# A change to a kernel

A Trainium2 kernel in Tile for eight cores. Each change is traced through the code before it is run; then its result is given, and at the end why.

## The inputs

From the reference program:

~~~python
kernel_name = 'mk_conv_preact_d4_conv_nhwc256_4b056c'
~~~

The reference program's inputs, by name, type and shape, before any split over the cores:

~~~text
x: bfloat16 [16, 64, 64, 256]
L0_conv_embeddings: bfloat16 [256, 1024]
L1_conv_Wf: bfloat16 [256, 32]
L1_conv_bf: bfloat16 [32]
L1_conv_Wg: bfloat16 [256, 32]
L1_conv_bg: bfloat16 [32]
L1_conv_Wh: bfloat16 [256, 256]
L1_conv_bh: bfloat16 [256]
L2_conv_w1: bfloat16 [256]
L2_conv_b1: bfloat16 [1]
L2_conv_w2: bfloat16 [256]
L2_conv_b2: bfloat16 [1]
L2_conv_w3: bfloat16 [256]
L2_conv_b3: bfloat16 [1]
L3_conv_w_qkv: bfloat16 [256, 384]
L3_conv_w_out: bfloat16 [128, 256]
L3_conv_b_out: bfloat16 [256]
L3_conv_gamma: bfloat16 [256]
L3_conv_beta: bfloat16 [256]
~~~

## The kernel

This version passes the check below.

~~~python
from concourse import bass, mybir
from concourse.libnrt import get_dma_mask_from_physical, logical_to_physical_core_id, PhysicalAddress, TRN2_NUM_CORES_PER_NODE
from concourse.masks import make_identity
F32 = mybir.dt.float32
BF = mybir.dt.bfloat16
U32 = mybir.dt.uint32
ALU = mybir.AluOpType
ACT = mybir.ActivationFunctionType
AX = mybir.AxisListType
NSM = 2
NG = 8
NT = 4
NK = NG * NT
T = 512
C = 256
KC = 1024
WARM = 48
GROUPS = [list(range(8))]
def input_shard_spec():
    return {"x": (("core_a", "core_b", "hbm"), None, None, None)}
def block_diagonal(nc, mask, size):
    nc.gpsimd.memset(mask, 0.0)
    pattern = [[-size, 128 // size], [0, size]]
    nc.gpsimd.affine_select(out=mask, in_=mask, compare_op=ALU.is_gt, fill=1.0, base=1 - size, pattern=pattern,
                            channel_multiplier=1)
    nc.gpsimd.affine_select(out=mask, in_=mask, compare_op=ALU.is_ge, fill=0.0, base=0, pattern=pattern,
                            channel_multiplier=1)
def kernel(tc, ins, outs):
    nc = tc.nc
    V, S, G, PE = nc.vector, nc.scalar, nc.gpsimd, nc.tensor
    out = outs[0]
    with (
        tc.sbuf_pool(name="const", bufs=1) as cp,
        tc.sbuf_pool(name="work", bufs=2) as wp,
        tc.psum_pool(name="pss", bufs=2) as pss,
        tc.psum_pool(name="psm", bufs=3) as psm,
        tc.psum_pool(name="psf", bufs=1) as psf,
        tc.tile_pool(name="dram", bufs=1, space=bass.MemoryType.DRAM) as dp,
        tc.manual_schedule(engines={mybir.EngineType.PE, mybir.EngineType.Activation, mybir.EngineType.DVE, mybir.EngineType.Pool}),
    ):
        def mm(shape, dt=F32):
            return psm.tile(shape, dt, name="mm", tag="mm")
        emb = cp.tile([128, 2, KC], BF, name="emb")
        xs = []
        for s in range(NSM):
            xs.append([cp.tile([128, NT, C], BF, name=f"x{s}_{g}") for g in range(NG)])
        def load(s, gs):
            xin = ins["x"][s].rearrange("a b c -> (a b) c").rearrange("(g t p) c -> g p t c", p=128, t=NT)
            for g in gs:
                nc.sync.dma_start(out=xs[s][g][:], in_=xin[g])
        nc.scalar.dma_start(out=emb[:], in_=ins["L0_conv_embeddings"].rearrange("(k p) n -> p k n", p=128))
        load(0, range(NG))
        onesb = cp.tile([128, 128], BF, name="onesb")
        V.memset(onesb[:], 1.0)
        halff = cp.tile([128, 128], F32, name="halff")
        V.memset(halff[:], -0.5)
        mhalf = cp.tile([128, 16], F32, name="mhalf")
        V.memset(mhalf[:], -0.5)
        ident = cp.tile([128, 128], BF, name="ident")
        make_identity(nc, ident[:])
        bd8 = cp.tile([128, 128], F32, name="bd8")
        block_diagonal(nc, bd8[:], 8)
        bgrp = cp.tile([128, 128], F32, name="bgrp")
        G.tensor_scalar(bgrp[:], bd8[:], 1.0 / (8 * 4096), None, ALU.mult)
        def copy(eng, o, i):
            if eng == "v":
                V.tensor_copy(o, i)
            else:
                S.copy(o, i)
        def new_sg():
            return wp.tile([128, NG, 4], F32, name="sg", bufs=3)
        def square(xt, eng, early=False):
            sq = wp.tile([128, NT, C], BF, name="e", bufs=3) if early else wp.tile([128, NT, C], BF, name="sq", bufs=2)
            if eng == "s":
                S.activation(sq[:], xt[:], ACT.Square)
            else:
                (V if eng == "v" else G).tensor_tensor(sq[:], xt[:], xt[:], ALU.mult)
            return sq
        def sums(sg, g, xt, sq, ceng="v"):
            st = mm([128, 2, 2, WARM])
            for k, src in enumerate((xt, sq)):
                for ch in range(2):
                    for t in range(NT):
                        PE.matmul(st[:, ch, k, :], src[:, t, ch * 128:(ch + 1) * 128], onesb[:, 0:WARM],
                                  start=t == 0, stop=t == NT - 1)
            copy(ceng, sg[:, g, :], st[:, :, :, 0:1].rearrange("p b c o -> p (b c o)"))
        nse = cp.tile([128, KC], F32, name="nse")
        tab = dp.tile([KC, C], BF, name="tab")
        def code_norms(h):
            esq = wp.tile([128, 2, 512], F32, name="sc", bufs=3)
            (G if h == 0 else V).tensor_tensor(esq[:], emb[:, :, h * 512:(h + 1) * 512], emb[:, :, h * 512:(h + 1) * 512], ALU.mult)
            yield
            V.tensor_tensor(esq[:, 0, :], esq[:, 0, :], esq[:, 1, :], ALU.add)
            yield
            ps = mm([128, 512])
            PE.matmul(ps[:], halff[:], esq[:, 0, :], start=True, stop=True)
            yield
            S.copy(nse[:, h * 512:(h + 1) * 512], ps[:])
            yield
        def code_table():
            tabs = wp.tile([128, 8, C], BF, name="sc", bufs=3)
            for kb in range(0, 8, 2):
                ps = mm([128, 2, C], BF)
                for k in range(2):
                    for ch in range(2):
                        PE.transpose(ps[:, k, ch * 128:(ch + 1) * 128], emb[:, ch, (kb + k) * 128:(kb + k + 1) * 128], ident[:])
                S.copy(tabs[:, kb:kb + 2, :], ps[:])
            nc.sync.dma_start(out=tab[:, :].rearrange("(k p) c -> p k c", p=128), in_=tabs[:])
        sg0 = new_sg()
        norms = [code_norms(h) for h in range(2)]
        next(norms[0])
        sq0 = {}
        for g in range(NG + 1):
            if g < NG:
                sq0[g] = square(xs[0][g], "vs"[g % 2])
            if g >= 1:
                sums(sg0, g - 1, xs[0][g - 1], sq0.pop(g - 1))
            if g in (3, 5, 6, 7):
                next(norms[0], None)
            if g in (2, 3, 6, 7):
                next(norms[1], None)
        wfg = cp.tile([128, 2, 64], BF, name="wfg")
        wh0 = wp.tile([128, NT, C], BF, name="h", bufs=3)
        w3 = cp.tile([128, 2, 3], BF, name="w3")
        wqkv = cp.tile([128, 2, 384], BF, name="wqkv")
        wout = cp.tile([128, C], BF, name="wout")
        bfg = cp.tile([64, 1], BF, name="bfg")
        bhb = cp.tile([128, C], BF, name="bhb")
        b3 = cp.tile([128, 3], BF, name="b3")
        gam = cp.tile([128, C], BF, name="gam")
        bet = cp.tile([128, C], BF, name="bet")
        brow0 = cp.tile([1, C], BF, name="brow0")
        wh = cp.tile([128, 2, C], BF, name="wh")
        bh = cp.tile([128, 2, C], F32, name="bh")
        b3f = cp.tile([128, 3], F32, name="b3f")
        bfgf = cp.tile([64, 1], F32, name="bfgf")
        wcat = cp.tile([128, 2 * C], BF, name="wcat")
        wmean = cp.tile([128, 1], F32, name="wmean")
        brow = cp.tile([1, 2 * C], BF, name="brow")
        btmp = cp.tile([1, C], F32, name="btmp")
        bmean = cp.tile([1, 1], F32, name="bmean")
        identf = cp.tile([128, 128], F32, name="identf")
        onesf = cp.tile([128, 128], F32, name="onesf")
        bd32 = cp.tile([128, 128], F32, name="bd32")
        attn = [cp.tile([128, NT, 128], BF, name=f"attn{i}") for i in range(2)]
        zcol = [cp.tile([128, NK, 128], BF, name=f"zcol{i}") for i in range(2)]
        vext = [cp.tile([128, NT, 130], BF, name=f"vext{i}") for i in range(2)]
        def load_weights():
            with nc.allow_non_contiguous_dma(reason="small weight vectors"):
                q = nc.sync
                q.dma_start(out=wfg[:, :, 0:32], in_=ins["L1_conv_Wf"].rearrange("(k p) n -> p k n", p=128))
                q.dma_start(out=wfg[:, :, 32:64], in_=ins["L1_conv_Wg"].rearrange("(k p) n -> p k n", p=128))
                q.dma_start(out=wh0[:, 0:2, :], in_=ins["L1_conv_Wh"].rearrange("(k p) n -> p k n", p=128))
                q.dma_start(out=wqkv[:], in_=ins["L3_conv_w_qkv"].rearrange("(k p) n -> p k n", p=128))
                q.dma_start(out=wout[:], in_=ins["L3_conv_w_out"][:, :])
                for i in range(3):
                    q.dma_start(out=w3[:, :, i:i + 1], in_=ins[f"L2_conv_w{i + 1}"].rearrange("(k p o) -> p k o", p=128, o=1))
                    q.dma_start(out=b3[:, i:i + 1], in_=ins[f"L2_conv_b{i + 1}"].rearrange("(o n) -> o n", o=1).to_broadcast([128, 1]))
                q.dma_start(out=bfg[0:32, :], in_=ins["L1_conv_bf"].rearrange("(n o) -> n o", o=1))
                q.dma_start(out=bfg[32:64, :], in_=ins["L1_conv_bg"].rearrange("(n o) -> n o", o=1))
                for t, n in ((bhb, "L1_conv_bh"), (gam, "L3_conv_gamma"), (bet, "L3_conv_beta")):
                    q.dma_start(out=t[:], in_=ins[n].rearrange("(o n) -> o n", o=1).to_broadcast([128, C]))
                q.dma_start(out=brow0[:], in_=ins["L3_conv_b_out"].rearrange("(o n) -> o n", o=1))
        def pool_consts():
            for a in zcol + attn:
                G.memset(a[:], 0.0)
            for a in vext:
                G.memset(a[:, :, 128:130], 1.0)
            make_identity(nc, identf[:])
            G.memset(onesf[:], 1.0)
            block_diagonal(nc, bd32[:], 32)
            G.tensor_scalar(bd32[:], bd32[:], 32.0 ** -0.5, None, ALU.mult)
        def weight_consts():
            G.tensor_scalar(wh[:], wh0[:, 0:2, :], 0.5, None, ALU.mult)
            for i in range(2):
                G.tensor_scalar(bh[:, i, :], bhb[:], 0.5, None, ALU.mult)
            G.tensor_copy(b3f[:], b3[:])
            G.tensor_copy(bfgf[:], bfg[:])
            yield
            wtmp = wp.tile([128, C], F32, name="th", bufs=2)
            V.tensor_reduce(wmean[:], wout[:], AX.X, ALU.add)
            V.tensor_scalar(wmean[:], wmean[:], -1.0 / C, None, ALU.mult)
            G.tensor_scalar(wtmp[:], wout[:], wmean[:], None, ALU.add)
            G.tensor_copy(wcat[:, 0:C], wtmp[:])
            G.tensor_tensor(wcat[:, C:], wtmp[:], gam[:], ALU.mult)
            yield
            V.tensor_reduce(bmean[:], brow0[:], AX.X, ALU.add)
            V.tensor_scalar(bmean[:], bmean[:], -1.0 / C, None, ALU.mult)
            G.tensor_scalar(btmp[:], brow0[:], bmean[:], 0.25, ALU.add, ALU.mult)
            G.tensor_copy(brow[:, 0:C], btmp[:])
            G.tensor_tensor(brow[:, C:], btmp[:], gam[0:1, :], ALU.mult)
            yield
        def stat(sg, g, xt, eng, lag, ceng="v", early=False):
            sq = square(xt, eng, early)
            for _ in range(lag):
                yield
            sums(sg, g, xt, sq, ceng)
            yield
        def stat_fin(d, key, sg):
            gp = mm([128, 4])
            sf = wp.tile([128, 4], F32, name="sf")
            V.tensor_reduce(sf[:], sg[:].rearrange("p g k -> p k g"), AX.X, ALU.add)
            PE.matmul(gp[:], bgrp[:], sf[:], start=True, stop=True)
            mv = wp.tile([128, 2, 2], F32, name="mv", bufs=4)
            V.tensor_copy(mv[:].rearrange("p a b -> p (a b)"), gp[:])
            rs = wp.tile([128, 2], F32, name="rs", bufs=4)
            nm = wp.tile([128, 2], F32, name="nm", bufs=4)
            V.tensor_tensor(rs[:], mv[:, :, 0], mv[:, :, 0], ALU.mult)
            V.tensor_tensor(rs[:], mv[:, :, 1], rs[:], ALU.subtract)
            V.tensor_scalar(rs[:], rs[:], 0.0, 1e-5, ALU.max, ALU.add)
            G.tensor_tensor(rs[:], rs[:], mhalf[:, 0:2], ALU.pow)
            yield
            V.scalar_tensor_tensor(nm[:], mv[:, :, 0], -1.0, rs[:], ALU.mult, ALU.mult)
            d[key] = (rs, nm)
            yield
        def normT(xt, rn, eng, hold=None, big=False):
            rs, nm = rn
            ps = pss.tile([128, 2, T], BF, name="sp", tag="sp") if big else mm([128, 2, T], BF)
            for ch in range(2):
                for t in range(NT):
                    PE.transpose(ps[:, ch, t * 128:(t + 1) * 128], xt[:, t, ch * 128:(ch + 1) * 128], ident[:])
            if hold:
                u = wp.tile([128, 2, T], BF, name="uh", bufs=19)
            else:
                u = wp.tile([128, 2, T], BF, name="uT", bufs=2)
            for ch in range(2):
                if eng[ch] == "v":
                    V.tensor_scalar(u[:, ch, :], ps[:, ch, :], rs[:, ch:ch + 1], nm[:, ch:ch + 1], ALU.mult, ALU.add)
                else:
                    S.activation(u[:, ch, :], ps[:, ch, :], ACT.Identity, bias=nm[:, ch:ch + 1], scale=rs[:, ch:ch + 1])
            return u
        def l0_index(d):
            if "pend" in d:
                xt, t, m, sc = d.pop("pend")
                ix = wp.tile([128, 8], U32, name="ix", bufs=4)
                V.max_index(ix[:], m[:, 1:2].to_broadcast([128, 8]), sc[:])
                G.indirect_dma_start(out=xt[:, t, :], out_offset=None, in_=tab[:, :],
                                     in_offset=bass.IndirectOffsetOnAxis(ap=ix[:, 0:1], axis=0), compute_op=ALU.add)
        def l0_chunk(d, xt, g, wide, sq_eng, u_eng):
            if g == 0:
                d["u0"] = normT(xt[0], d["rn0"], u_eng)
                yield
            u = d["u0"]
            for t in range(NT):
                sc = wp.tile([128, KC], F32, name="sc", bufs=3)
                m = wp.tile([128, 2], F32, name="m", bufs=4)
                big = pss.tile([128, 2, T], F32, name="sp", tag="sp") if wide else None
                for h in range(2):
                    ps = big[:, h, :] if wide else mm([128, 512])[:]
                    for ch in range(2):
                        PE.matmul(ps, u[:, ch, t * 128:(t + 1) * 128], emb[:, ch, h * 512:(h + 1) * 512],
                                  start=ch == 0, stop=ch == 1)
                    if not wide:
                        V.tensor_tensor_reduce(sc[:, h * 512:(h + 1) * 512], ps, nse[:, h * 512:(h + 1) * 512], 1.0,
                                               -3.0e38 if h == 0 else m[:, 0:1], ALU.add, ALU.max, accum_out=m[:, h:h + 1])
                    if h == 0:
                        if t == 1 and g < NG - 1:
                            d["u0"] = normT(xt[g + 1], d["rn0"], u_eng)
                        if t == 1 and g > 1:
                            sums(d["s1"], g - 2, xt[g - 2], d["sq1"][g - 2], "s" if wide else "v")
                    yield
                if wide:
                    V.tensor_tensor_reduce(sc[:], big[:].rearrange("p a b -> p (a b)"), nse[:], 1.0, -3.0e38,
                                           ALU.add, ALU.max, accum_out=m[:, 1:2])
                l0_index(d)
                d["pend"] = (xt[g], t, m, sc)
                if t == 2 and g > 0:
                    d["sq1"].append(square(xt[g - 1], sq_eng))
                yield
        def l0_end(d, xt, eng):
            g = NG - 1
            l0_index(d)
            yield
            yield
            yield
            sums(d["s1"], g - 1, xt[g - 1], d["sq1"][g - 1])
            sq = square(xt[g], eng)
            yield
            yield
            yield
            sums(d["s1"], g, xt[g], sq)
            yield
        def l1_chunk(d, xt, g, wide, u_eng, sq_eng):
            u = normT(xt[g], d["rn1"], u_eng, hold=wide)
            yield
            if not wide:
                yield
            fg = wp.tile([32, 2, T], BF, name="fg", bufs=2)
            ps = mm([64, T])
            for ch in range(2):
                PE.matmul(ps[:], wfg[:, ch, :], u[:, ch, :], start=ch == 0, stop=ch == 1)
            S.activation(fg[:, 0, :], ps[0:32, :], ACT.Identity, bias=bfgf[0:32, :])
            V.tensor_scalar(fg[:, 1, :], ps[32:64, :], bfgf[32:64, :], None, ALU.add)
            if not wide:
                yield
            h = wp.tile([128, NT, C], BF, name="h", bufs=3)
            big = pss.tile([128, NT, C], F32, name="sp", tag="sp") if wide else None
            for tp in range(2):
                ps = big[:, 2 * tp:2 * tp + 2, :] if wide else mm([128, 2, C])[:]
                for t in range(2):
                    for ch in range(2):
                        PE.matmul(ps[:, t, :], u[:, ch, (2 * tp + t) * 128:(2 * tp + t + 1) * 128], wh[:, ch, :],
                                  start=ch == 0, stop=ch == 1)
                if not wide:
                    V.tensor_tensor(h[:, 2 * tp:2 * tp + 2, :], ps, bh[:], ALU.add)
                    yield
            if wide:
                V.tensor_tensor(h[:], big[:], bh[:, 0:1, :].to_broadcast([128, NT, C]), ALU.add)
                yield
            sp = mm([128, NT, 64])
            for t in range(NT):
                for r in range(2):
                    o = t * 128 + r * 64
                    PE.matmul(sp[r * 64:(r + 1) * 64, t, :], fg[:, 1, o:o + 64], fg[:, 0, o:o + 64], start=True, stop=True)
            at = attn[g % 2]
            for r in range(2):
                sl = slice(r * 64, (r + 1) * 64)
                th = wp.tile([128, NT, 64], F32, name="th", bufs=2) if r == 0 else th
                S.activation(th[sl], sp[sl, :, :], ACT.Tanh, scale=0.5)
                G.tensor_scalar(at[sl, :, sl], th[sl], 1.0, None, ALU.add)
            yield
            if not wide:
                yield
            big = pss.tile([128, NT, C], F32, name="sp", tag="sp") if wide else None
            for tp in range(2):
                ps = big[:, 2 * tp:2 * tp + 2, :] if wide else mm([128, 2, C])[:]
                for k in range(2):
                    t = 2 * tp + k
                    PE.matmul(ps[:, k, :], at[:, t, :], h[:, t, :], start=True, stop=True)
                if not wide:
                    V.tensor_tensor(xt[g][:, 2 * tp:2 * tp + 2, :], ps, xt[g][:, 2 * tp:2 * tp + 2, :], ALU.add)
                    yield
            if wide:
                V.tensor_tensor(xt[g][:], big[:], xt[g][:], ALU.add)
                yield
            yield from stat(d["s2"], g, xt[g], sq_eng, 2 if wide else 4, early=wide)
        def pr_chunk(d, xt, g, u_eng):
            u = normT(xt[g], d["rn2"], u_eng, hold="u2")
            d["u2"].append(u)
            yield
            pp = mm([128, NT, 4])
            for t in range(NT):
                for ch in range(2):
                    PE.matmul(pp[:, t, 0:3], u[:, ch, t * 128:(t + 1) * 128], w3[:, ch, :], start=ch == 0, stop=ch == 1)
            V.tensor_tensor(d["av"][:, g * NT:(g + 1) * NT, :], pp[:, :, 0:3],
                            b3f[:].unsqueeze(1).to_broadcast([128, NT, 3]), ALU.add)
            yield
        def l2_prep(d, s):
            av = d["av"]
            gm = wp.tile([128, 2], F32, name="gm")
            V.tensor_reduce(gm[:, 0:1], av[:, :, 0], AX.X, ALU.max)
            V.tensor_reduce(gm[:, 1:2], av[:, :, 0], AX.X, ALU.min)
            V.tensor_scalar(gm[:, 1:2], gm[:, 1:2], -1.0, None, ALU.mult)
            ncl = zcol[0]
            V.memset(ncl[:, :, 6:9], 1.0)
            ra = wp.tile([128, NK, 1], F32, name="ra")
            a0 = av[:, :, 0:1]
            V.tensor_copy(ncl[:, :, 0:3], a0.to_broadcast([128, NK, 3]))
            V.tensor_tensor(ra[:], a0, ncl[:, :, 0:1], ALU.subtract)
            V.tensor_copy(ncl[:, :, 3:5], ra[:].to_broadcast([128, NK, 2]))
            V.tensor_tensor(ncl[:, :, 5:6], ra[:], ncl[:, :, 3:4], ALU.subtract)
            yield
            pt = mm([2, 128])
            PE.transpose(pt[:], gm[:], identf[:])
            g4 = wp.tile([2, 1], F32, name="g4")
            V.tensor_reduce(g4[:], pt[:], AX.X, ALU.max)
            d4 = wp.tile([2, 2], F32, name="d4")
            V.tensor_scalar(d4[:], identf[0:2, 0:2], g4[:], None, ALU.mult)
            nr = wp.tile([128, NK, 128], BF, name="nr")
            d["nr"] = nr
            for h in range(4):
                pn = mm([128, 8, 128], BF)
                for j in range(8):
                    PE.transpose(pn[:, j, :], ncl[:, 8 * h + j, :], ident[:])
                copy("sv"[h % 2], nr[:, 8 * h:8 * h + 8, :], pn[:])
                yield
            pb = mm([128, 2])
            PE.matmul(pb[:], onesf[0:2, :], d4[:], start=True, stop=True)
            ex = wp.tile([128, 2], F32, name="ex")
            V.tensor_copy(ex[:], pb[:])
            tcq = wp.tile([128, NK, 2], F32, name="tcq")
            V.tensor_copy(tcq[:, :, 0], av[:, :, 1])
            pm = wp.tile([128, NK], F32, name="pm")
            V.tensor_scalar(pm[:], av[:, :, 1], ex[:, 0:1], -1.0, ALU.mult, ALU.mult)
            V.scalar_tensor_tensor(tcq[:, :, 1], av[:, :, 1], ex[:, 1:2], pm[:], ALU.mult, ALU.min)
            mcl = zcol[1]
            mc6 = mcl[:, :, 0:12].rearrange("p n (k j) -> p n k j", j=6)
            rt = wp.tile([128, NK, 2], F32, name="rt")
            V.tensor_copy(mc6[:, :, :, 0], tcq[:])
            V.tensor_tensor(rt[:], tcq[:], mc6[:, :, :, 0], ALU.subtract)
            V.tensor_copy(mc6[:, :, :, 1], rt[:])
            V.tensor_tensor(mc6[:, :, :, 2], rt[:], mc6[:, :, :, 1], ALU.subtract)
            V.tensor_copy(mcl[:, :, 3:5], mcl[:, :, 0:2])
            V.tensor_copy(mcl[:, :, 5:6], mcl[:, :, 0:1])
            xcf = wp.tile([128, NK * 4 + WARM], BF, name="xc")
            xc = xcf[:, 0:NK * 4].rearrange("p (n k) -> p n k", k=4)
            V.memset(xcf[:, NK * 4:], 0.0)
            V.tensor_copy(xc[:, :, 0:1], av[:, :, 2:3])
            V.tensor_tensor(xc[:, :, 1:2], av[:, :, 2:3], xc[:, :, 0:1], ALU.subtract)
            V.memset(xc[:, :, 2:4], 1.0)
            d["xc"] = xcf
            yield
            d["mr"] = []
            for g in range(NG):
                pq = mm([128, T], BF)
                for t in range(NT):
                    PE.transpose(pq[:, t * 128:(t + 1) * 128], mcl[:, g * NT + t, :], ident[:])
                mr = wp.tile([128, T], BF, name="mr", bufs=11)
                copy("vs"[g % 2] if s == 0 else "v", mr[:], pq[:])
                d["mr"].append(mr)
                if g == 0 or s == 1:
                    yield
            yield
        def l2_sim(d, g, i):
            sp = pss.tile([128, 2, T], F32, name="sp", tag="sp")
            j, jj = divmod(i, 2)
            for k in range(2):
                q = 2 * jj + k
                PE.matmul(sp[:, k, :], d["nr"][:, NT * j + q, :], d["mr"][g][:], start=True, stop=True)
            return sp
        def l2_exp(sp):
            e = wp.tile([128, 2, T], BF, name="e", bufs=3)
            S.activation(e[:], sp[:], ACT.Exp)
            return e
        def l2_red(d, fp, e, i):
            j, jj = divmod(i, 2)
            for k in range(2):
                q = 2 * jj + k
                for mb in range(NT):
                    first = i == 0 and k == 0 and mb == 0
                    last = i == 15 and k == 1 and mb == NT - 1
                    PE.matmul(fp[:, mb, :], e[:, k, mb * 128:(mb + 1) * 128], d["xc"][:, 4 * (NT * j + q):4 * (NT * j + q) + WARM],
                              start=first, stop=last, skip_group_check=True)
        def l2_tail(d, xt, u, g, fs, sq_eng):
            nu = wp.tile([128, NT], F32, name="nu")
            V.tensor_tensor(nu[:], fs[:, :, 0], fs[:, :, 1], ALU.add)
            V.reciprocal(fs[:, :, 2], fs[:, :, 2])
            V.tensor_tensor(nu[:], nu[:], fs[:, :, 2], ALU.mult)
            yield
            gt = wp.tile([128, NT], F32, name="gt")
            S.activation(gt[:], nu[:], ACT.Tanh, scale=0.5)
            yield
            V.tensor_scalar(gt[:], gt[:], 0.5, 0.5, ALU.mult, ALU.add)
            for tp in range(2):
                ps = mm([128, 2, C])
                for k in range(2):
                    t = 2 * tp + k
                    for ch in range(2):
                        PE.matmul(ps[:, k, ch * 128:(ch + 1) * 128], u[:, ch, t * 128:(t + 1) * 128], ident[:],
                                  start=True, stop=True)
                for k in range(2):
                    t = 2 * tp + k
                    V.scalar_tensor_tensor(xt[:, t, :], ps[:, k, :], gt[:, t:t + 1], xt[:, t, :], ALU.mult, ALU.add)
                yield
            yield from stat(d["s3"], g, xt, sq_eng, 7 if sq_eng == "g" else 3)
        def xadd(xt, g):
            G.tensor_tensor(xt[g][:], xt[g][:], bet[:].unsqueeze(1).to_broadcast([128, NT, C]), ALU.add)
        def p1_chunk(d, xt, g, u_eng, wide):
            u = normT(xt[g], d["rn3"], u_eng, hold="u3", big=wide)
            d["u3"].append(u)
            if not wide or g < NG - 2:
                xadd(xt, g)
            yield
            kt = mm([128, T])
            for ch in range(2):
                PE.matmul(kt[:], wqkv[:, ch, 128:256], u[:, ch, :], start=ch == 0, stop=ch == 1)
            V.tensor_reduce(d["kmx"][:, g:g + 1], kt[:], AX.X, ALU.max)
            yield
        def kfin(d):
            km = wp.tile([128, 1], BF, name="km")
            V.tensor_reduce(km[:], d["kmx"][:], AX.X, ALU.max)
            kf = wp.tile([128, 1], F32, name="kf")
            V.tensor_copy(kf[:], km[:])
            nd = wp.tile([128, 128], BF, name="nd")
            V.tensor_scalar(nd[:], ident[:], kf[:], -1.0, ALU.mult, ALU.mult)
            d["nd"] = nd
            yield
        def p2_wide(d, xt, g):
            u, nd, acc = d["u3"][g], d["nd"], d["acc"]
            qk = pss.tile([128, 2, T], F32, name="sp", tag="sp")
            for t in range(NT):
                for ch in range(2):
                    PE.matmul(qk[:, 0, t * 128:(t + 1) * 128], u[:, ch, t * 128:(t + 1) * 128], wqkv[:, ch, 0:128], start=ch == 0, stop=ch == 1)
            for t in range(NT):
                for ch in range(2):
                    PE.matmul(qk[:, 1, t * 128:(t + 1) * 128], u[:, ch, t * 128:(t + 1) * 128], wqkv[:, ch, 128:256], start=ch == 0, stop=False)
                PE.matmul(qk[:, 1, t * 128:(t + 1) * 128], onesb[:], nd[:], start=False, stop=True)
            qp = qk[:, 0, :].rearrange("p (a b) -> p a b", b=32)
            qm = wp.tile([128, NT * 4, 1], F32, name="qm")
            V.tensor_reduce(qm[:, :, 0], qp, AX.X, ALU.max)
            qd = wp.tile([128, NT * 4, 32], F32, name="qd")
            V.tensor_tensor(qd[:], qp, qm[:].to_broadcast([128, NT * 4, 32]), ALU.subtract)
            yield
            vp = mm([128, NT, 128])
            for t in range(NT):
                for ch in range(2):
                    PE.matmul(vp[:, t, :], u[:, ch, t * 128:(t + 1) * 128], wqkv[:, ch, 256:384], start=ch == 0, stop=ch == 1)
            qe = wp.tile([128, NT * 4, 32], BF, name="qe")
            S.activation(qe[:], qd[:], ACT.Exp)
            ke = wp.tile([128, NT, 128], BF, name="ke")
            S.activation(ke[:].rearrange("p t k -> p (t k)"), qk[:, 1, :], ACT.Exp)
            ve = vext[g % 2]
            V.tensor_copy(ve[:, :, 0:128], vp[:])
            qs = wp.tile([128, NT * 4, 1], F32, name="qs")
            V.tensor_reduce(qs[:, :, 0], qe[:], AX.X, ALU.add)
            V.reciprocal(qs[:], qs[:])
            qn = wp.tile([128, NT * 4, 32], BF, name="qn")
            G.tensor_tensor(qn[:], qe[:], qs[:].to_broadcast([128, NT * 4, 32]), ALU.mult)
            yield
            for t in range(NT):
                PE.matmul(acc[:], ke[:, t, :], ve[:, t, 0:129], start=g == 0 and t == 0, stop=g == NG - 1 and t == NT - 1,
                          skip_group_check=True)
            pq = mm([128, T], BF)
            qf = qn[:].rearrange("p (t h) d -> p t (h d)", t=NT)
            for t in range(NT):
                PE.transpose(pq[:, t * 128:(t + 1) * 128], qf[:, t, :], ident[:])
            qt = wp.tile([128, T], BF, name="qt", bufs=NG)
            S.copy(qt[:], pq[:])
            d["qt"].append(qt)
            yield
        def p2_chunk(d, g):
            u, nd, acc = d["u3"][g], d["nd"], d["acc"]
            qp = mm([128, NT * 4, 32])
            for t in range(NT):
                for ch in range(2):
                    PE.matmul(qp[:, 4 * t:4 * t + 4, :], u[:, ch, t * 128:(t + 1) * 128], wqkv[:, ch, 0:128], start=ch == 0, stop=ch == 1)
            qm = wp.tile([128, NT * 4, 1], F32, name="qm")
            V.tensor_reduce(qm[:, :, 0], qp[:], AX.X, ALU.max)
            qd = wp.tile([128, NT * 4, 32], F32, name="qd")
            V.tensor_tensor(qd[:], qp[:], qm[:].to_broadcast([128, NT * 4, 32]), ALU.subtract)
            yield
            yield
            kp = mm([128, NT, 128])
            for t in range(NT):
                for ch in range(2):
                    PE.matmul(kp[:, t, :], u[:, ch, t * 128:(t + 1) * 128], wqkv[:, ch, 128:256], start=ch == 0, stop=False)
                PE.matmul(kp[:, t, :], onesb[:], nd[:], start=False, stop=True)
            qe = wp.tile([128, NT * 4, 32], BF, name="qe")
            S.activation(qe[:], qd[:], ACT.Exp)
            ke = wp.tile([128, NT, 128], BF, name="ke")
            S.activation(ke[:], kp[:], ACT.Exp)
            yield
            vp = mm([128, NT, 128])
            for t in range(NT):
                for ch in range(2):
                    PE.matmul(vp[:, t, :], u[:, ch, t * 128:(t + 1) * 128], wqkv[:, ch, 256:384], start=ch == 0, stop=ch == 1)
            ve = vext[g % 2]
            copy("v", ve[:, :, 0:128], vp[:])
            qs = wp.tile([128, NT * 4, 1], F32, name="qs")
            V.tensor_reduce(qs[:, :, 0], qe[:], AX.X, ALU.add)
            V.reciprocal(qs[:], qs[:])
            qn = wp.tile([128, NT * 4, 32], BF, name="qn")
            G.tensor_tensor(qn[:], qe[:], qs[:].to_broadcast([128, NT * 4, 32]), ALU.mult)
            yield
            yield
            cx = mm([128, 129])
            for t in range(NT):
                PE.matmul(cx[:], ke[:, t, :], ve[:, t, 0:129], start=t == 0, stop=t == NT - 1)
            if g == 0:
                V.tensor_copy(acc[:], cx[:])
            else:
                V.tensor_tensor(acc[:], cx[:], acc[:], ALU.add)
            yield
            pq = mm([128, T], BF)
            qf = qn[:].rearrange("p (t h) d -> p t (h d)", t=NT)
            for t in range(NT):
                PE.transpose(pq[:, t * 128:(t + 1) * 128], qf[:, t, :], ident[:])
            qt = wp.tile([128, T], BF, name="qt", bufs=NG)
            copy("v", qt[:], pq[:])
            d["qt"].append(qt)
            yield
        def l3_mat(d):
            acc = d["acc"]
            rk = wp.tile([128, 1], F32, name="rk")
            V.reciprocal(rk[:], acc[:, 128:129])
            cb = wp.tile([128, 128], BF, name="cb")
            V.scalar_tensor_tensor(cb[:], acc[:, 0:128], rk[:], bd32[:], ALU.mult, ALU.mult)
            yield
            pt = mm([128, 128], BF)
            PE.transpose(pt[:], cb[:], ident[:])
            ct = wp.tile([128, 128], BF, name="ct")
            V.tensor_copy(ct[:], pt[:])
            yield
            pm = mm([128, 2 * C])
            PE.matmul(pm[:], ct[:], wcat[:], start=True, stop=False)
            PE.matmul(pm[:], onesb[0:1, :], brow[:], start=False, stop=True)
            ms = wp.tile([128, 2 * C], BF, name="ms")
            V.tensor_copy(ms[:], pm[:])
            d["ms"] = ms
            yield
        def p3_var(d, g):
            qt, ms = d["qt"][g], d["ms"]
            mva = wp.tile([128, NT, 2], F32, name="mva", bufs=4)
            for tp in range(2):
                ps = mm([128, 2, C])
                for k in range(2):
                    t = 2 * tp + k
                    PE.matmul(ps[:, k, :], qt[:, t * 128:(t + 1) * 128], ms[:, 0:C], start=True, stop=True)
                for k in range(2):
                    t = 2 * tp + k
                    bs = wp.tile([128, 6], F32, name="bs", bufs=4)
                    V.bn_stats(bs[:], ps[:, k, :])
                    V.bn_aggr(mva[:, t, :], bs[:])
                yield
            rl = wp.tile([128, NT], F32, name="rl", bufs=NG + 1)
            V.tensor_scalar(rl[:], mva[:, :, 1], 1e-3, None, ALU.add)
            G.tensor_tensor(rl[:], rl[:], mhalf[:, 0:NT], ALU.pow)
            d["rl"].append(rl)
            yield
        def p3_out(d, xt, s, g):
            qt, ms, rl = d["qt"][g], d["ms"], d["rl"][g]
            for tp in range(2):
                ps = mm([128, 2, C])
                for k in range(2):
                    t = 2 * tp + k
                    PE.matmul(ps[:, k, :], qt[:, t * 128:(t + 1) * 128], ms[:, C:], start=True, stop=True)
                for k in range(2):
                    t = 2 * tp + k
                    V.scalar_tensor_tensor(xt[g][:, t, :], ps[:, k, :], rl[:, t:t + 1], xt[g][:, t, :], ALU.mult, ALU.add)
                yield
            yield
            send(s, g, xt[g][:].rearrange("p t c -> p (t c)"))
            yield
        def wide_var(d, g):
            qt, ms = d["qt"][g], d["ms"]
            big = pss.tile([128, NT, C], F32, name="sp", tag="sp")
            for t in range(NT):
                PE.matmul(big[:, t, :], qt[:, t * 128:(t + 1) * 128], ms[:, 0:C], start=True, stop=True)
            bs = [wp.tile([128, 6], F32, name="bs", bufs=4) for _ in range(NT)]
            for t in range(NT):
                V.bn_stats(bs[t][:], big[:, t, :])
            mva = wp.tile([128, NT, 2], F32, name="mva", bufs=4)
            for t in range(NT):
                V.bn_aggr(mva[:, t, :], bs[t][:])
            rl = wp.tile([128, NT], F32, name="rl", bufs=NG + 1)
            V.tensor_scalar(rl[:], mva[:, :, 1], 1e-3, None, ALU.add)
            G.tensor_tensor(rl[:], rl[:], mhalf[:, 0:NT], ALU.pow)
            d["rl"].append(rl)
        def wide_out(d, xt, s, g):
            qt, ms, rl = d["qt"][g], d["ms"], d["rl"][g]
            ps = [mm([128, 2, C]) for _ in range(2)]
            for t in range(NT):
                PE.matmul(ps[t // 2][:, t % 2, :], qt[:, t * 128:(t + 1) * 128], ms[:, C:], start=True, stop=True)
            y = [wp.tile([128, C], BF, name="y", bufs=3) for _ in range(2)]
            for t in range(2):
                S.activation(y[t][:], ps[0][:, t, :], ACT.Copy, scale=rl[:, t:t + 1])
            for t in range(2, NT):
                V.scalar_tensor_tensor(xt[g][:, t, :], ps[1][:, t - 2, :], rl[:, t:t + 1], xt[g][:, t, :], ALU.mult, ALU.add)
            for t in range(2):
                V.tensor_tensor(xt[g][:, t, :], y[t][:], xt[g][:, t, :], ALU.add)
            send(s, g, xt[g][:].rearrange("p t c -> p (t c)"))
        def send(s, g, ot):
            st = [wp.tile([128, NT * C], BF, name="uh", bufs=19) for _ in range(7)]
            with tc.collective(replica_groups=GROUPS, shared_outs=[t[:] for t in st], sems=1, stream="o", alternate_barrier_sems=True) as cc:
                (recv,) = cc.sems
                for arm in tc.SwitchCoreId([mybir.EngineType.Pool]):
                    r = arm.logical % 8
                    first = (arm.logical - r) % TRN2_NUM_CORES_PER_NODE
                    phys = [logical_to_physical_core_id(first + i, arm.node_id_4, trn_type="TRN2") for i in range(8)]
                    pa = PhysicalAddress.from_phys(phys[0])
                    if r != 0:
                        cc.remote_dma(st[r - 1][:], ot, remote_sem=recv, pid=pa.pnc, routing_id=arm.pa.rid,
                                      dma_engine_mask=get_dma_mask_from_physical(phys[r], phys[0]))
                    else:
                        inc = sum(bin(get_dma_mask_from_physical(p, phys[0])).count("1") for p in phys[1:])
                        cc.wait_entry_barrier(synchronizes=[t[:] for t in st])
                        cc.wait_inc(recv, inc, acquire=[t[:] for t in st])
            with tc.If(nc.sync.partition_id() == 0):
                for r in range(8):
                    dst = out[NSM * r + s].rearrange("a b c -> (a b) c").rearrange("(g t p) c -> g p t c", p=128, t=NT)[g]
                    src = ot if r == 0 else st[r - 1][:]
                    nc.sync.dma_start(out=dst, in_=src.rearrange("p (t c) -> p t c", c=C))
        def stagger(gens, lag):
            gens = list(gens)
            live, nxt, wait = [], 0, 0
            while live or nxt < len(gens):
                if nxt < len(gens) and wait <= 0:
                    live.append(gens[nxt])
                    nxt += 1
                    wait = lag
                wait -= 1
                for x in live[::-1]:
                    try:
                        next(x)
                    except StopIteration:
                        live.remove(x)
                yield
        def front0(s, d, fast):
            xt = xs[s]
            d["s1"], d["s2"] = new_sg(), new_sg()
            d["u2"], d["sq1"] = [], []
            d["av"] = wp.tile([128, NK, 3], F32, name="av")
            for g in range(NG):
                yield from l0_chunk(d, xt, g, fast, "g", "ss" if fast else "vv")
        def front1(s, d, fast):
            xt = xs[s]
            yield from l0_end(d, xt, "s" if fast else "g")
            yield from stat_fin(d, "rn1", d["s1"])
            yield from stagger([l1_chunk(d, xt, g, fast, "ss" if fast else "vv", "gs"[g % 2] if fast else "v") for g in range(NG)], 1 if fast else 5)
            yield from stat_fin(d, "rn2", d["s2"])
            yield from stagger([pr_chunk(d, xt, g, "ss" if fast else "vv") for g in range(NG)], 1)
            yield from l2_prep(d, s)
        def front(s, d, fast):
            yield from front0(s, d, fast)
            yield from front1(s, d, fast)
        def s0(s, d, eng):
            sg = new_sg()
            yield from stagger([stat(sg, g, xs[s][g], eng[g % len(eng)], 1) for g in range(NG)], 1)
            yield from stat_fin(d, "rn0", sg)
        def mid(s, d, sq_eng):
            d["s3"] = new_sg()
            sims, es, tails = {}, {}, []
            total = NG * 16
            fp = None
            for i in range(total + 2):
                if i == 0:
                    sims[0] = l2_sim(d, 0, 0)
                if i + 1 < total:
                    sims[i + 1] = l2_sim(d, *divmod(i + 1, 16))
                if i < total:
                    es[i] = l2_exp(sims.pop(i))
                k = i - 1
                if 0 <= k < total:
                    g, n = divmod(k, 16)
                    if n == 0:
                        fp = psf.tile([128, NT, WARM], F32, name="fp", tag="fp")
                    l2_red(d, fp, es.pop(k), n)
                    if n == 15:
                        fs = wp.tile([128, NT, 3], F32, name="fs")
                        V.tensor_copy(fs[:], fp[:, :, 0:3])
                        tails.append(l2_tail(d, xs[s][g], d["u2"][g], g, fs, sq_eng))
                for x in list(tails):
                    try:
                        next(x)
                    except StopIteration:
                        tails.remove(x)
                yield
            d["tails"] = tails
        def mid_end(d):
            tails = d["tails"]
            while tails:
                for x in list(tails):
                    try:
                        next(x)
                    except StopIteration:
                        tails.remove(x)
                yield
            yield from stat_fin(d, "rn3", d["s3"])
        def back(s, d, wide):
            xt = xs[s]
            d["u3"], d["qt"] = [], []
            d["kmx"] = wp.tile([128, NG], F32, name="kmx")
            d["acc"] = wp.tile([128, 129], F32, name="acc")
            yield from stagger([p1_chunk(d, xt, g, "ss" if wide and g % 2 else "vv", wide) for g in range(NG)], 1)
            yield from kfin(d)
            if wide:
                d["acc"] = psf.tile([128, 129], F32, name="fp", tag="fp")
                yield from stagger([p2_wide(d, xt, g) for g in range(NG)], 1)
                for g in range(NG - 2, NG):
                    xadd(xt, g)
            else:
                yield from stagger([p2_chunk(d, g) for g in range(NG)], 3)
            yield from l3_mat(d)
            d["rl"] = []
            if not wide:
                yield from stagger([p3_var(d, g) for g in range(NG)], 3)
        def last(s, d, wide):
            xt = xs[s]
            if not wide:
                yield from stagger([p3_out(d, xt, s, g) for g in range(NG)], 4)
                return
            wide_var(d, 0)
            for g in range(NG):
                if g + 1 < NG:
                    wide_var(d, g + 1)
                wide_out(d, xt, s, g)
                yield
        def run(gen):
            for _ in gen:
                pass
        def chain(*gens):
            for x in gens:
                yield from x
        def weave(main, *fills, drain=True):
            a, done, live = 0, [0] * len(fills), [True] * len(fills)
            for _ in main:
                a += 1
                for k, (fill, lo, hi, n) in enumerate(fills):
                    while live[k] and a > lo and done[k] * (hi - lo) < (a - lo) * n:
                        try:
                            next(fill)
                            done[k] += 1
                        except StopIteration:
                            live[k] = False
            print("WV", a, done, live)
            if drain:
                for fill, *_ in fills:
                    run(fill)
        da, db = {}, {}
        run(stat_fin(da, "rn0", sg0))
        code = front0(0, da, True)
        next(code)
        code_table()
        load_weights()
        load(1, range(NG))
        pool_consts()
        side = chain(weight_consts(), s0(1, db, "s"))
        for n, _ in enumerate(code):
            if n % 5 == 4:
                next(side, None)
        run(side)
        fb = front(1, db, False)
        weave(front1(0, da, True), (fb, 0, 46, 42), drain=False)
        import itertools
        fb, fb2 = itertools.tee(fb) if False else (fb, None)
        weave(mid(0, da, "g"), (fb, 0, 128, 112))
        weave(mid(1, db, "v"), (chain(mid_end(da), back(0, da, False)), 0, 78, 80), (last(0, da, False), 78, 132, 33))
        run(mid_end(db))
        run(back(1, db, True))
        run(last(1, db, True))
~~~

## The check

Each version is built for the chip and then run in the instruction-level simulator with its race detector on. The run must end, and the outputs must be finite and agree with the reference within bounds. A version can fail by a data race, a semaphore race, a deadlock, NaN or inf, wrong values, a read of memory that it has not written, or a refusal by the build. The simulator fills memory that was never written with NaN and refuses most reads of bytes that still belong to an earlier tile. Tile gives a tile its slot at its first write; tiles of one tag take their slots in the order in which the code first writes them, while other ready work may be reordered; a deadlock over slots is found when the kernel is built.

## Change 1, to the kernel above

~~~diff
--- before.py
+++ after.py
@@ -792,7 +792,6 @@
                             done[k] += 1
                         except StopIteration:
                             live[k] = False
-            print("WV", a, done, live)
             if drain:
                 for fill, *_ in fills:
                     run(fill)
@@ -811,9 +810,7 @@
         run(side)
         fb = front(1, db, False)
         weave(front1(0, da, True), (fb, 0, 46, 42), drain=False)
-        import itertools
-        fb, fb2 = itertools.tee(fb) if False else (fb, None)
-        weave(mid(0, da, "g"), (fb, 0, 128, 112))
+        weave(mid(0, da, "g"), (fb, 0, 128, 142))
         weave(mid(1, db, "v"), (chain(mid_end(da), back(0, da, False)), 0, 78, 80), (last(0, da, False), 78, 132, 33))
         run(mid_end(db))
         run(back(1, db, True))
~~~

### Trace

1. Hunks in order.
   - Hunk 1 removes `print("WV", a, done, live)` from `weave`; it touches no tile.
   - Hunk 2 removes `import itertools` and the `tee` line, and changes the fill of `mid(0, da, "g")` from `(fb, 0, 128, 112)` to `(fb, 0, 128, 142)`. It moves steps of `front(1, db, False)` against `mid(0)`. Shared tags: `mm`, `sq`, `uh`, `mr`, `nr`, `xc`, `sg`, `rs`, `nm`.

2. The removed names. The old line evaluates to `(fb, None)` because the condition is `False`, so `fb` stays the same generator. `fb2` and `itertools` have no other use. This closes at once.

3. Pace. `weave` uses `if`, not `while`, inside the loop over fills, so a fill advances at most once per main step. The test is `done*128 < a*142`: a=1 gives 0 < 142, a=2 gives 128 < 284, a=130 gives 129*128 < 18460. Every main step thus takes one fill step. `mid` yields `total + 2` = 130 times, so 130 fill steps are woven; before, about 114 were. `drain=True` still runs the rest before `mid(1)` starts.

4. Where does `fb` stand?
   - `front0` yields 1 + 8*4*3 = 97.
   - `l0_end` gives 7 and `stat_fin` 2.
   - The L1 stagger, with lag 5 and 14 yields per chunk, gives about 50. Another 2 follow for `rn2`, about 10 for `pr_chunk`, and 15 for `l2_prep`.
   - The total is about 183. The previous weave consumed about 41, leaving about 142.
   
   So `pr_chunk` of sample 1 falls near main steps 117 to 127, and `l2_prep` starts near step 128, mostly in the drain.

5. Does `l2_prep(1)` overwrite something `mid(0)` still reads? `zcol` is read only by the transposes of `l2_prep`. `nr` and `xc` have the pool's two slots, one per sample. `mr` has 11 slots: sample 0 holds eight, sample 1 takes three free ones, and its tile j needs sample 0's tile j-3. The eighth needs `mr[4]`, whose last `l2_sim` is i=79, issued at about main step 79, long before. No cycle there.

6. Does `uh` with `bufs=19` suffice? `pr_chunk(0)` left eight in `u2`, read by `l2_tail` up to the end. `pr_chunk(1)` adds eight: 16 of 19. L1 of sample 1 uses `uT` because `hold=wide` is False. `send` comes only in the next weave.

7. Can `sq` with `bufs=2` block? It is the tightest tag.
   - The tail of `mid(0)` squares on Pool, then `stat` waits 7 yields before `sums`; a tail has 12 yields and starts every 16 steps, so it holds one tile at most.
   - In `front0`, the square comes at `t == 2` of a chunk (step 8 of 12), and its `sums` at `t == 1` of the next (step 15); the next square is at step 20. One tile.
   - `l0_end` issues `sums` for g-1 before `square(xt[g], eng)`. One tile.
   - In L1, lag 4 against stagger 5: square at step x, `sums` at x+4, next square at x+5. One tile.
   
   The sum is two at any point of the printed order, whatever the phase between the generators. A new square therefore finds a slot whose readers were issued earlier, and the slots come from a free pool rather than by fixed rotation.

8. `mm` with three banks: does any fill step hold a bank over a yield? `l0_chunk` reads `ps` by `tensor_tensor_reduce` before its yield; `l1_chunk`, `stat_fin`, `pr_chunk` and each `l2_prep` loop evacuate in the same step, as `l2_tail` does. `sp` and `fp` are not used by the narrow front. Each tile owns its own bank, so the Trainium skill's bank-collision rule on PSUM is met by tracked dependencies.

9. `sg` with three slots: `s3` of sample 0 stays live through the weave; `s1` of sample 1 is reduced by `stat_fin` "rn1" before the first write of `s2`. Two live. `rs` and `nm` have four slots; during `mid(0)` sample 1 adds only rn1 and rn2, while `rn3` of sample 0 is still made after the drain.

10. Values: sample 1 works on `xs[1]` and `db`, `mid(0)` on `xs[0]` and `da`; no accumulation group is split differently. `attn` is used by L1 of sample 1 alone in this span.

11. Weighing. No operand, shape or dependence changes; only the interleave does. The riskiest point is the shared `sq` tag, closed by `sums` being issued before the next square in each generator. The forecast is that it passes.

Verdict before the run: it passes the check (chance of passing: 93 in 100).

### Result

The version passed the check.

## Why change 1 passed

A near version deadlocked:

~~~text
concourse.bass_interp.DeadlockException: Deadlock detected!
Tile mr_4516 (needed by I-4517, InstTensorCopy from kernel.py::67) is waiting for a slot of tag 'mr' (without tag= or offset=, a tile's tag is its name) of pool 'work' (bufs=11); all of that tag's slots are held by mr_2429, mr_2436, mr_2443, mr_2450, mr_2457, mr_4430, mr_4437, mr_4475, mr_4482, mr_4489, mr_4509.
Tile fp_4588 (needed by I-4589, InstMatmult from kernel.py::432) is waiting for a slot of tag 'fp' (without tag= or offset=, a tile's tag is its name) of pool 'psf' (bufs=1); all of that tag's slots are held by fp_3945.
[cut]
~~~

From that version to this one:

~~~diff
--- before.py
+++ after.py
@@ -793,5 +793,4 @@
                         except StopIteration:
                             live[k] = False
-            print("WV", a, done, live)
             if drain:
                 for fill, *_ in fills:
@@ -812,7 +811,5 @@
         fb = front(1, db, False)
         weave(front1(0, da, True), (fb, 0, 46, 42), drain=False)
-        import itertools
-        fb, fb2 = itertools.tee(fb) if False else (fb, None)
-        weave(mid(0, da, "g"), (fb, 0, 128, 400))
+        weave(mid(0, da, "g"), (fb, 0, 128, 142))
         weave(mid(1, db, "v"), (chain(mid_end(da), back(0, da, False)), 0, 78, 80), (last(0, da, False), 78, 132, 33))
         run(mid_end(db))
~~~

The place that could break is the tag `mr`: `mr = wp.tile([128, T], BF, name="mr", bufs=11)`. Sample 0 holds eight slots, so sample 1's tile j (from 0) with j of 3 or more reuses the slot of sample 0's tile j-3, whose last reader is an `l2_sim` of `mid(0, ...)`.

`weave` tests its quota in a `while`. At `(fb, 0, 128, 142)`, 41 of the 183 fill yields are already spent. Tile 3 comes at main step 123 and tile 7 at 127. Their slots' last readers, sims 15 and 79, are issued at steps 15 and 79.

At 400 the fill runs 3.125 per step, and tile 6 comes at step 45, while sim 63, the last reader of tile 3, comes at step 63. The message fits: five older `mr` ids and six newer ones hold all 11 slots, and `mr_4516` waits. Likely the loop closes through `fp` (`bufs=1`): the blocked copy to `mr_4516` stands ahead on VectorE of `V.tensor_copy(fs[:], fp[:, :, 0:3])`, which frees `fp_3945`. `fp_4588` then holds TensorE before sim 63.

The rule that decides it, from the code and the message: on engines listed in `tc.manual_schedule`, as here, a tile issued after its slot's last reader waits on no later code, unless that reader is itself held behind a blocked instruction, as `fp_3945`'s is; one issued before it blocks its engine, and deadlocks if that reader depends on later work of the blocked engine. Tile 5 (`mr_4509`) also comes at step 45, ahead of sim 47, the last reader of tile 2, yet the message shows it holding a slot: sim 47 comes at step 47, before the next `fp` tile at step 50, while sim 63 comes after it. The build finds this, so nothing reached a chip.

The trace in hindsight. The forecast was right. Step 5 decided it: tile j needs j-3, and sim 79 is issued at step 79.

Step 3 is false in "`weave` uses `if`, not `while`" and in "one fill step" for every main step. The code says `while`. The quota lets a=1 take 2 and allows 145 by a=130, so all 142 remaining steps are woven, not the 130 that step 3 states. With `if`, 400 would pace the fill exactly as 142 would.

Step 4 is false in "117 to 127" and "mostly in the drain": `pr_chunk` starts at main step 106 and `l2_prep` runs from 115 to 128, all inside the weave. Its 183 and 142 recount correctly.

Step 5 is inexact in "`zcol` is read only by the transposes of `l2_prep`": VectorE instructions of `l2_prep` read `ncl` and `mcl` too. No code outside `l2_prep` reads them, so its conclusion stands.

Step 11 is false in calling `sq` the riskiest point: the near version broke at `mr`. The pass settles the slot doubts on `uh`, `sg` and `mm` for this pace only.

To carry over. When a change alters how fast one generator is woven into another, read whether the pacing test is `if` or `while`, then for each shared tag compare the step of each reuse with the step that issues the old tile's last reader.
